# A change to a kernel

A Trainium2 kernel in Tile for eight cores. Each change is traced through the code before it is run; then its result is given, and at the end why.

## The inputs

From the reference program:

~~~python
kernel_name = 'mk_adj_ffn_d1_adj_r2_58df77'
~~~

The reference program's inputs, by name, type and shape, before any split over the cores:

~~~text
x: bfloat16 [3327, 256]
adj: bfloat16 [3327, 3327]
L0_gnn_W: bfloat16 [4, 64, 64]
L0_gnn_V: bfloat16 [4, 2, 64, 1]
L0_gnn_enc_bn_gamma: bfloat16 [256]
L0_gnn_enc_bn_beta: bfloat16 [256]
L0_gnn_enc_mlp_W: bfloat16 [256, 256]
L0_gnn_enc_mlp_b: bfloat16 [256]
L0_gnn_enc_mlp_bn_gamma: bfloat16 [256]
L0_gnn_enc_mlp_bn_beta: bfloat16 [256]
L0_gnn_dec_mlp_W: bfloat16 [256, 256]
L0_gnn_dec_mlp_b: bfloat16 [256]
L0_gnn_dec_mlp_bn_gamma: bfloat16 [256]
L0_gnn_dec_mlp_bn_beta: bfloat16 [256]
L0_ffn_Wg: bfloat16 [256, 8]
L0_ffn_bg: bfloat16 [8]
L0_ffn_W1: bfloat16 [8, 256, 1024]
L0_ffn_b1: bfloat16 [8, 1024]
L0_ffn_W2: bfloat16 [8, 1024, 256]
L0_ffn_b2: bfloat16 [8, 256]
~~~

## The kernel

This version passes the check below.

~~~python
import concourse.bass as bass
import concourse.tile as tile
from concourse import mybir
dt = mybir.dt
ALU = mybir.AluOpType
AF = mybir.ActivationFunctionType
BF, F32 = dt.bfloat16, dt.float32
N, F, H = 3327, 256, 4
NT = 26
L = 416
E = 8
FF = 1024
GROUPS = [list(range(8))]
ITS = [(0, 128), (128, 128), (256, 128), (384, 32)]
def input_shard_spec():
    return {}
def kernel(tc, ins, outs):
    nc = tc.nc
    V, S, G, T = nc.vector, nc.scalar, nc.gpsimd, nc.tensor
    out = outs[0]
    pid = nc.partition_id()
    i0 = pid * 384
    c0 = nc.s_assert_within(3072 + 32 * pid - (pid // 4), 3072, 3295,
                            skip_runtime_bounds_check_because="pid is in range(8)")
    x, adj = ins["x"], ins["adj"]
    from contextlib import ExitStack
    es = ExitStack()
    with es:
        es.enter_context(nc.allow_low_precision(reason="bf16 intermediates"))
        cst = es.enter_context(tc.sbuf_pool(name="cst", bufs=1))
        sm = es.enter_context(tc.sbuf_pool(name="sm", bufs=1))
        big = es.enter_context(tc.sbuf_pool(name="big", bufs=1))
        W1 = big.tile([128, E, 2, FF], BF, name="W1")
        Pg = tc.tile_pool(name="Pp", bufs=1, side="right")
        Pp = Pg.__enter__()
        P = Pp.tile([128, NT, H, L], BF, name="P")
        W2a = big.tile([128, 4, 8, F], BF, name="W2a")
        XA = [big.tile([128, NT, 128], BF, name=f"XA{c}") for c in range(2)]
        p0 = tc.sbuf_pool(name="p0", bufs=1)
        p0p = p0.__enter__()
        p00 = tc.sbuf_pool(name="p00", bufs=1)
        p00p = p00.__enter__()
        xl = cst.tile([128, 4, F], BF, name="xl")
        nc.sync.dma_start(out=xl[:, 0:3, :], in_=x[bass.ds(i0, 384), :].rearrange("(k p) f -> p k f", p=128))
        nc.sync.dma_start(out=xl[0:32, 3, :], in_=x[bass.ds(c0, 32), :])
        def load_adj(a, b):
            nc.sync.dma_start_transpose(out=P[:, a:b, 0, 0:384], in_=adj[bass.ds(i0, 384), a * 128:b * 128])
            nc.sync.dma_start_transpose(out=P[:, a:b, 0, 384:416], in_=adj[bass.ds(c0, 32), a * 128:b * 128])
        Wn = p0p.tile([128, 2, 64], BF, name="Wn")
        nc.scalar.dma_start(out=Wn[:], in_=ins["L0_gnn_W"].rearrange("(c r) d e -> (r d) c e", r=2))
        Vr = p00p.tile([128, 2, 2, 64], BF, name="Vr")
        Vv = ins["L0_gnn_V"].rearrange("(c r) w e o -> r c w (e o)", r=2)
        for r in range(2):
            nc.scalar.dma_start(out=Vr[64 * r:64 * r + 64], in_=Vv[r].unsqueeze(0).to_broadcast([64, 2, 2, 64]))
        names = ["enc_bn_gamma", "enc_bn_beta", "enc_mlp_b", "enc_mlp_bn_gamma", "enc_mlp_bn_beta",
                 "dec_mlp_b", "dec_mlp_bn_gamma", "dec_mlp_bn_beta"]
        rows = p0p.tile([128, 128], BF, name="rows")
        We = p0p.tile([128, 2, F], BF, name="We")
        Wd = p0p.tile([128, 2, F], BF, name="Wd")
        Wg = cst.tile([128, 2, E], BF, name="Wg")
        bgb = cst.tile([128, E], BF, name="bgb")
        b2 = cst.tile([E, F], BF, name="b2")
        ident = cst.tile([128, 128], BF, name="ident")
        inv256 = p0p.tile([128, 128], BF, name="inv256")
        Wf = p00p.tile([128, 2, 8], F32, name="Wf")
        Wbd = p0p.tile([128, 2, 128], BF, name="Wbd")
        zero = p0p.tile([128, 128], BF, name="zero")
        i256 = cst.tile([128, 1], BF, name="i256")
        mhalf = cst.tile([128, 32], F32, name="mhalf")
        ones1 = cst.tile([128, 1], BF, name="ones1")
        flags = cst.tile([128, 8], F32, name="flags")
        cnt = cst.tile([128, 1], F32, name="cnt")
        stl = sm.tile([128, 4, 6], F32, name="stl")
        mvl = sm.tile([128, 4, 2], F32, name="mvl")
        warm = sm.tile([128, 4], F32, name="warm")
        warmb = cst.tile([128, L], BF, name="warmb")
        V.memset(warmb[:], 0.0)
        def rsqrt(dst, src_var, eps):
            V.tensor_scalar(dst, src_var, eps, None, ALU.add)
            G.tensor_tensor(dst, dst, mhalf[:, 0:dst.shape[1]], op=ALU.pow)
        with tc.psum_pool(name="acc", bufs=1) as accp:
            acc = [accp.tile([128, 512], F32, name=f"acc{c}") for c in range(2)]
            sums = accp.tile([128, 4, H], F32, name="sums")
            ps = tc.psum_pool(name="ps", bufs=2)
            psp = ps.__enter__()
            order = tc.manual_schedule(engines={nc.tensor.engine, nc.vector.engine, nc.scalar.engine})
            order.__enter__()
            G.memset(ident[:], 0.0)
            G.affine_select(out=ident[:], in_=ident[:], compare_op=ALU.not_equal, fill=1.0,
                            base=0, pattern=[[-1, 128]], channel_multiplier=1)
            G.memset(Wbd[:], 0.0)
            V.memset(Wf[:], 0.0)
            V.memset(inv256[:], 1.0 / 256)
            V.memset(mvl[:], 1.0)
            V.memset(zero[:], 0.0)
            G.memset(i256[:], 1.0 / 256)
            G.memset(mhalf[:], -0.5)
            G.memset(ones1[:], 1.0)
            V.memset(flags[:], 1.0)
            V.memset(flags[:, 4:5], 0.0)
            V.memset(rows[:], 0.0)
            V.memset(warm[:], 0.0)
            for c in range(2):
                for r in range(2):
                    q = slice(64 * r, 64 * r + 64)
                    G.tensor_copy(Wbd[q, c, r * 64:r * 64 + 64], Wn[q, c, :])
            prod = p00p.tile([128, 2, 2, 64], F32, name="prod")
            wvf = p00p.tile([128, 2, 2], F32, name="wvf")
            for w in range(2):
                V.tensor_tensor(prod[:, :, w, :], Wn[:], Vr[:, :, w, :], op=ALU.mult)
            V.reduce_sum(wvf[:], prod[:], axis=mybir.AxisListType.X)
            for r in range(2):
                for c in range(2):
                    q = slice(64 * r, 64 * r + 64)
                    V.tensor_copy(Wf[q, c, 2 * c + r:8:4], wvf[q, c, :])
            Wfb = p00p.tile([128, 2, 8], BF, name="Wfb")
            V.tensor_copy(Wfb[:], Wf[:])
            xlT = cst.tile([128, 2, L], BF, name="xlT")
            tpl = [psp.tile([128, 512], BF, name=f"tpl{c}", tag="a") for c in range(2)]
            for c in range(2):
                for k, (l0, n) in enumerate(ITS):
                    T.transpose(tpl[c][:, l0:l0 + n], xl[:n, k, c * 128:(c + 1) * 128], ident[:n, :n])
                S.copy(xlT[:, c, :], tpl[c][:, 0:L])
            mwf = psp.tile([128, 8], F32, name="mwf", tag="b")
            for c in range(2):
                T.matmul(mwf[:], lhsT=inv256[:], rhs=Wfb[:, c, :], start=(c == 0), stop=(c == 1))
            for k, (l0, n) in enumerate(ITS):
                V.bn_stats(stl[:n, k, :], xl[:n, k, :])
            for k, (l0, n) in enumerate(ITS):
                V.bn_aggr(mvl[:n, k, :], stl[:n, k, :])
            rsl = sm.tile([128, 4], F32, name="rsl")
            tml = sm.tile([128, 4], F32, name="tml")
            V.tensor_scalar(tml[:], mvl[:, :, 1], 1e-5, None, ALU.add)
            S.sqrt(tml[:], tml[:])
            S.activation(warm[:], warm[:], AF.Tanh)
            Wfc = p00p.tile([128, 2, 2, 8], BF, name="Wfc")
            V.tensor_tensor(Wf[:], Wf[:], mwf[:].unsqueeze(1).to_broadcast([128, 2, 8]), op=ALU.subtract)
            V.tensor_copy(Wfc[:, 0], Wf[:])
            V.tensor_tensor(Wfc[:, 1], Wf[:], Wfc[:, 0], op=ALU.subtract)
            V.reciprocal(rsl[:], tml[:])
            fps = psp.tile([128, 4, 8], F32, name="fps", tag="b")
            for k, (l0, n) in enumerate(ITS):
                for i in range(4):
                    T.matmul(fps[:n, k, :], lhsT=xlT[:, i // 2, l0:l0 + n], rhs=Wfc[:, i % 2, i // 2, :],
                             start=(i == 0), stop=(i == 3))
            mw = psp.tile([128, F], F32, name="mw", tag="b")
            for c in range(2):
                T.matmul(mw[:, c * 128:c * 128 + 128], lhsT=inv256[:], rhs=Wbd[:, c, :], start=True, stop=True)
            fl = sm.tile([128, 2, 4, H], F32, name="fl")
            f1h = sm.tile([128, 4, H], BF, name="f1h")
            kn = ((slice(0, 3), 128), (slice(3, 4), 32))
            for kk, n in kn:
                V.tensor_tensor(fl[:n, 1, kk, :], fps[:n, kk, 4:8],
                                rsl[:n, kk].unsqueeze(2).to_broadcast([n, kk.stop - kk.start, H]), op=ALU.mult)
            F2 = sm.tile([128, NT, H], F32, name="F2")
            F2c = sm.tile([32, 8, H], F32, name="F2c")
            with tc.collective(replica_groups=GROUPS, shared_outs=[F2[:, 0:24, :], F2c[:]], sems=1) as cc:
                (r1,) = cc.sems
                i1 = cc.remote_dma_broadcast_einops(F2[:, 0:24, :], fl[:, 1, 0:3, :], remote_sem=r1, repeat="R p k f -> S p (R k) f")
                i1 += cc.remote_dma_broadcast_einops(F2c[:], fl[0:32, 1, 3, :], remote_sem=r1, repeat="R p f -> S p R f")
                cc.wait_inc(r1, i1, acquire=[F2[:, 0:24, :], F2c[:]])
            for kk, n in kn:
                V.tensor_tensor(f1h[:n, kk, :], fps[:n, kk, 0:4],
                                rsl[:n, kk].unsqueeze(2).to_broadcast([n, kk.stop - kk.start, H]), op=ALU.mult)
            F1b = p0p.tile([128, H, L], BF, name="F1b")
            for h in range(H):
                f1p = psp.tile([128, L], F32, name="f1p", tag="a")
                for k, (l0, n) in enumerate(ITS):
                    T.matmul(f1p[:, l0:l0 + n], lhsT=f1h[:n, k, h:h + 1].to_broadcast([n, 128]), rhs=ident[:n, :n],
                             start=True, stop=True)
                (S.copy if h % 2 else V.tensor_copy)(F1b[:, h, :], f1p[:])
            load_adj(0, 4)
            load_adj(4, 10)
            load_adj(10, 25)
            nc.sync.dma_start_transpose(out=P[:, 25:26, 0, 0:384], in_=adj[bass.ds(i0, 384), 3199:3327])
            nc.sync.dma_start_transpose(out=P[:, 25:26, 0, 384:416], in_=adj[bass.ds(c0, 32), 3199:3327])
            mws = p0p.tile([128, F], F32, name="mws")
            Wcf = p0p.tile([128, 2, F], F32, name="Wcf")
            Wcen = p0p.tile([128, 2, 2, F], BF, name="Wcen")
            S.copy(mws[:], mw[:])
            for c in range(2):
                o = slice(128 - c * 128, 256 - c * 128)
                q = slice(c * 128, c * 128 + 128)
                S.mul(Wcf[:, c, o], mws[:, o], -1.0)
                G.tensor_tensor(Wcf[:, c, q], Wbd[:, c, :], mws[:, q], op=ALU.subtract)
            XwL = p0p.tile([128, 2, 4, 128], BF, name="XwL")
            def emit_xw(k):
                l0, n = ITS[k]
                xw = psp.tile([128, F], F32, name="xw", tag="b")
                for i in range(4):
                    T.matmul(xw[:n, :], lhsT=xlT[:, i // 2, l0:l0 + n], rhs=Wcen[:, i % 2, i // 2, :],
                             start=(i == 0), stop=(i == 3))
                V.tensor_scalar(XwL[:n, :, k, :], xw[:n, :].rearrange("p (c f) -> p c f", c=2), rsl[:n, k:k + 1], None, ALU.mult)
            p00.__exit__(None, None, None)
            up = tc.sbuf_pool(name="up", bufs=3)
            upp = up.__enter__()
            Us = {}
            def emit_u(t):
                U = Us[t] = upp.tile([128, H, L], BF, name="U")
                for h in range(H):
                    V.tensor_scalar(U[:, h, :], F1b[:, h, :], F2[:, t, h:h + 1], None, ALU.add)
                S.activation(U[:], U[:], AF.Tanh, scale=0.5)
            def emit_exp(t):
                S.activation(Us[t][:], Us[t][:], AF.Exp, scale=0.5)
            def emit_mask(t):
                U = Us.pop(t)
                if t == 25:
                    G.memset(P[0:1, 25, 0, :], 0.0)
                V.tensor_tensor(P[:, t, 1:4], U[:, 1:4], P[:, t, 0:1, :].to_broadcast([128, 3, L]), op=ALU.mult)
                V.tensor_tensor(P[:, t, 0], U[:, 0], P[:, t, 0, :], op=ALU.mult)
            def emit_pe(t):
                for h in range(H):
                    c, r = h // 2, (h % 2) * 64
                    T.matmul(acc[c][r:r + 64, 0:L], lhsT=XA[c][:, t, r:r + 64], rhs=P[:, t, h, :],
                             start=(t == 0), stop=(t == NT - 1))
                for k, (l0, n) in enumerate(ITS):
                    for h in range(H):
                        T.matmul(sums[:n, k, h:h + 1], lhsT=P[:, t, h, l0:l0 + n], rhs=ones1[:],
                                 start=False, stop=(t == NT - 1), skip_group_check=True)
            for c in range(2):
                S.copy(Wcen[:, 0, c], Wcf[:, c, :])
            emit_u(0)
            for c in range(2):
                V.tensor_tensor(Wcen[:, 1, c], Wcf[:, c, :], Wcen[:, 0, c], op=ALU.subtract)
            emit_xw(0)
            emit_xw(1)
            emit_u(1)
            emit_exp(0)
            emit_xw(2)
            emit_xw(3)
            emit_u(2)
            emit_exp(1)
            XwC = [p0p.tile([32, 8, 128], BF, name=f"XwC{c}") for c in range(2)]
            with tc.collective(replica_groups=GROUPS, shared_outs=[XA[c][:, 0:24, :] for c in range(2)] +
                               [XwC[c][:] for c in range(2)], sems=1) as cc:
                (r2,) = cc.sems
                i2 = 0
                for c in range(2):
                    i2 += cc.remote_dma_broadcast_einops(XA[c][:, 0:24, :], XwL[:, c, 0:3, :], remote_sem=r2, repeat="R p k f -> S p (R k) f")
                    i2 += cc.remote_dma_broadcast_einops(XwC[c][:], XwL[0:32, c, 3, :], remote_sem=r2, repeat="R p f -> S p R f")
                cc.wait_inc(r2, i2, acquire=[XA[c][:, 0:24, :] for c in range(2)] + [XwC[c][:] for c in range(2)])
            for R in range(8):
                q = 32 * (R % 4)
                G.tensor_copy(F2[q:q + 32, 24 + R // 4, :], F2c[:, R, :])
                for c in range(2):
                    G.tensor_copy(XA[c][q:q + 32, 24 + R // 4, :], XwC[c][:, R, :])
            for i, n in enumerate(names):
                nc.sync.dma_start(out=rows[2 * i:2 * i + 2, :], in_=ins["L0_gnn_" + n][:].rearrange("(a b) -> a b", b=128))
            nc.sync.dma_start(out=rows[64:128, :], in_=ins["L0_ffn_b1"][:, :].rearrange("e (a b) -> (e a) b", b=128))
            nc.sync.dma_start(out=We[:], in_=ins["L0_gnn_enc_mlp_W"][:, :].rearrange("(a p) f -> p a f", p=128))
            nc.sync.dma_start(out=Wd[:], in_=ins["L0_gnn_dec_mlp_W"][:, :].rearrange("(a p) f -> p a f", p=128))
            nc.sync.dma_start(out=Wg[:], in_=ins["L0_ffn_Wg"][:, :].rearrange("(a p) f -> p a f", p=128))
            nc.sync.dma_start(out=bgb[:], in_=ins["L0_ffn_bg"][:].unsqueeze(0).to_broadcast([128, E]))
            nc.sync.dma_start(out=b2[:], in_=ins["L0_ffn_b2"][:, :])
            prm = cst.tile([128, 128], F32, name="prm")
            nb = cst.tile([128, 4], F32, name="nb")
            WbdT = cst.tile([128, 2, 128], BF, name="WbdT")
            WeT = cst.tile([128, 2, F], BF, name="WeT")
            WdT = cst.tile([128, 2, F], BF, name="WdT")
            Wgb = sm.tile([128, 2, E], F32, name="Wgb")
            Wgc = cst.tile([128, 2, 2, E], BF, name="Wgc")
            zs = sm.tile([128, 2], F32, name="zs")
            benc = sm.tile([128, 2], F32, name="benc")
            cen = sm.tile([128, 2], F32, name="cen")
            by0 = sm.tile([128, 2], F32, name="by0")
            eps5 = cst.tile([128, 1], F32, name="eps5")
            eps6 = cst.tile([128, 1], F32, name="eps6")
            G.memset(eps5[:], 1e-5)
            G.memset(eps6[:], 1e-6)
            def par(n, c):
                i = 2 * names.index(n) + c
                return prm[:, i:i + 1]
            def par2(n):
                i = 2 * names.index(n)
                return prm[:, i:i + 2]
            def prep0():
                V.tensor_copy(cnt[:], flags[:, bass.ds(pid, 1)])
                tp2 = psp.tile([128, 128], BF, name="tp2", tag="a")
                T.transpose(tp2[:], rows[:], ident[:])
                V.tensor_copy(prm[:], tp2[:])
                V.tensor_scalar(nb[:, 2:4], par2("dec_mlp_b"), -1.0, None, ALU.mult)
            def prep1():
                tp = psp.tile([128, 256], BF, name="tp", tag="a")
                for c in range(2):
                    T.transpose(tp[:, c * 128:(c + 1) * 128], Wbd[:, c, :], ident[:])
                V.tensor_copy(WbdT[:].rearrange("p a b -> p (a b)"), tp[:, 0:256])
            def prep2(src, dst):
                tp3 = psp.tile([128, 2, F], BF, name="tp3", tag="a")
                for a in range(2):
                    for c in range(2):
                        T.transpose(tp3[:, c, a * 128:(a + 1) * 128], src[:, a, c * 128:(c + 1) * 128], ident[:])
                V.tensor_copy(dst[:], tp3[:])
            def prep3():
                be1b = sm.tile([128, 2], BF, name="be1b")
                V.tensor_copy(be1b[:], par2("enc_bn_beta"))
                zb = psp.tile([128, 2], F32, name="zb", tag="a")
                for m in range(2):
                    for c in range(2):
                        T.matmul(zb[:, m:m + 1], lhsT=WeT[:, c, m * 128:(m + 1) * 128], rhs=be1b[:, c:c + 1],
                                 start=(c == 0), stop=(c == 1))
                V.tensor_tensor(benc[:], zb[:], par2("enc_mlp_b"), op=ALU.add)
                V.tensor_scalar(nb[:, 0:2], benc[:], -1.0, None, ALU.mult)
                V.tensor_scalar(cen[:], nb[:, 0:2], 0.0, None, ALU.max)
                V.tensor_scalar(zs[:], benc[:], 0.0, None, ALU.min)
                S.activation(zs[:], zs[:], AF.Exp)
            def prep4():
                V.tensor_tensor(cen[:], cen[:], zs[:], op=ALU.add)
                be2b = sm.tile([128, 2], BF, name="be2b")
                V.tensor_copy(be2b[:], par2("enc_mlp_bn_beta"))
                by = psp.tile([128, 2], F32, name="by", tag="a")
                for c in range(2):
                    T.matmul(by[:, c:c + 1], lhsT=WbdT[:, c, :], rhs=be2b[:, c:c + 1], start=True, stop=True)
                V.tensor_copy(by0[:], by[:])
            def prep5():
                mg = psp.tile([128, E], F32, name="mg", tag="a")
                for c in range(2):
                    T.matmul(mg[:], lhsT=inv256[:], rhs=Wg[:, c, :], start=(c == 0), stop=(c == 1))
                V.tensor_tensor(Wgb[:], Wg[:], mg[:].unsqueeze(1).to_broadcast([128, 2, E]), op=ALU.subtract)
                V.tensor_copy(Wgc[:, 0], Wgb[:])
                V.tensor_tensor(Wgc[:, 1], Wgb[:], Wgc[:, 0], op=ALU.subtract)
            preps = {12: prep0, 13: prep1, 14: lambda: prep2(We, WeT), 15: lambda: prep2(Wd, WdT), 16: prep3, 18: prep4, 19: prep5}
            T.matmul(sums[:].rearrange("p a b -> p (a b)"), lhsT=zero[:], rhs=zero[:, 0:16], start=True, stop=False,
                     skip_group_check=True)
            for t in range(NT):
                if 8 <= t < 24:
                    e = (t - 8) // 2
                    if t % 2 == 0:
                        G.tensor_copy(W1[0:1, e, 0, 0:1], P[0:1, t - 1, 0, 0:1])
                        nc.sync.dma_start(out=W1[:, e], in_=ins["L0_ffn_W1"][e].rearrange("(c p) f -> p c f", p=128))
                    elif e < 4:
                        G.tensor_copy(W2a[0:1, e, 0, 0:1], P[0:1, t - 1, 0, 0:1])
                        nc.sync.dma_start(out=W2a[:, e], in_=ins["L0_ffn_W2"][e].rearrange("(m p) f -> p m f", p=128))
                emit_mask(t)
                if t + 3 < NT:
                    emit_u(t + 3)
                if t + 2 < NT:
                    emit_exp(t + 2)
                if t in preps:
                    preps[t]()
                emit_pe(t)
            order.__exit__(None, None, None)
            up.__exit__(None, None, None)
            rec = sm.tile([128, 4, H], F32, name="rec")
            V.memset(rec[:], 1.0)
            V.tensor_scalar(rec[:, 0:3, :], sums[:, 0:3, :], 1e-30, None, ALU.max)
            V.tensor_scalar(rec[0:32, 3, :], sums[0:32, 3, :], 1e-30, None, ALU.max)
            V.reciprocal(rec[:], rec[:])
            rech = sm.tile([128, 2, 4, H], BF, name="rech")
            V.tensor_copy(rech[:, 0], rec[:])
            V.tensor_tensor(rech[:, 1], rec[:], rech[:, 0], op=ALU.subtract)
            Rb = cst.tile([128, 2, L], F32, name="Rb")
            XaT = cst.tile([128, 2, L], F32, name="XaT", tag="hf", bufs=1)
            for c in range(2):
                rbp = psp.tile([128, L], F32, name="rbp", tag="b")
                for k, (l0, n) in enumerate(ITS):
                    for r in range(2):
                        for w in range(2):
                            T.matmul(rbp[64 * r:64 * r + 64, l0:l0 + n],
                                     lhsT=rech[:n, w, k, 2 * c + r:2 * c + r + 1].to_broadcast([n, 64]),
                                     rhs=ident[:n, :n], start=(w == 0), stop=(w == 1))
                S.copy(Rb[:, c, :], rbp[:])
                V.tensor_tensor(XaT[:, c, :], acc[c][:, 0:L], Rb[:, c, :], op=ALU.mult)
            ps.__exit__(None, None, None)
        p0.__exit__(None, None, None)
        late = es.enter_context(tc.sbuf_pool(name="late", bufs=1))
        ps2 = es.enter_context(tc.psum_pool(name="ps2", bufs=1))
        order = tc.manual_schedule(engines={nc.tensor.engine, nc.vector.engine, nc.scalar.engine})
        order.__enter__()
        def keep_warm(n, tag):
            junk = ps2.tile([128, 512], F32, name="junk", tag=tag)
            for _ in range(n):
                T.matmul(junk[:, 0:L], lhsT=ident[:], rhs=warmb[:], start=True, stop=True)
        def load_table(func):
            S.activation(warm[:], warm[:], func)
        def bn_local(st, src, c):
            V.bn_stats(st[:, c, 0:6], src[:, 0:384])
            V.bn_stats(st[:, c, 6:12], src[:, 385:416])
            V.tensor_copy(st[:, c, 13:14], src[:, 384:385])
        def bn_tile(tagn):
            st = sm.tile([128, 2, 15], F32, name="st" + tagn)
            V.memset(st[:, :, 12:15], 0.0)
            for c in range(2):
                V.tensor_copy(st[:, c, 12:13], cnt[:])
            return st
        def bn_exchange(st, tagn):
            al = sm.tile([128, 2, 8, 15], F32, name="al" + tagn)
            with tc.collective(replica_groups=GROUPS, shared_outs=[al[:]], sems=1) as cc:
                (recv,) = cc.sems
                inc = cc.remote_dma_broadcast_einops(al[:], st[:], remote_sem=recv, repeat="R p c f -> S p c R f")
                cc.wait_inc(recv, inc, acquire=[al[:]])
            return al
        def bn_coeffs(al, gname, tagn, on_act):
            mvv = sm.tile([128, 2, 2], F32, name="mvv" + tagn)
            for c in range(2):
                V.bn_aggr(mvv[:, c, :], al[:, c].rearrange("p r f -> p (r f)"))
            sc = sm.tile([128, 2], F32, name="sc" + tagn)
            if on_act:
                S.activation(sc[:], mvv[:, :, 1], AF.Sqrt, bias=eps6[:])
                V.reciprocal(sc[:], sc[:])
            else:
                rsqrt(sc[:], mvv[:, :, 1], 1e-6)
            V.tensor_tensor(sc[:], sc[:], par2(gname), op=ALU.mult)
            return sc, mvv[:, :, 0]
        def bn_mean(sc, mv, tagn):
            sm_ = sm.tile([128, 2], F32, name="smn" + tagn)
            V.tensor_tensor(sm_[:], sc[:], mv, op=ALU.mult)
            return sm_
        def matvec(WT, xb, mps, c):
            for m in range(2):
                for mp in mps[m]:
                    T.matmul(mp[:], lhsT=WT[:, c, m * 128:(m + 1) * 128], rhs=xb[:, c, :], start=(c == 0), stop=(c == 1))
        def two_banks(tag, bufs):
            return [ps2.tile([128, L], F32, name="zz", tag=tag, bufs=bufs) for _ in range(2)]
        def exps(z, bias):
            ex = late.tile([128, L], F32, name="ex", tag="ex", bufs=2)
            S.activation(ex[:], z, AF.Exp, bias=bias)
            return ex
        st1 = bn_tile("1")
        st2_ = bn_tile("2")
        st3 = bn_tile("3")
        load_table(AF.Sqrt)
        for c in range(2):
            bn_local(st1, XaT[:, c, :], c)
        keep_warm(13, "gacc1")
        al1 = bn_exchange(st1, "1")
        sc1, mv1 = bn_coeffs(al1, "enc_bn_gamma", "1", True)
        load_table(AF.Exp)
        ncp = sm.tile([128, 2], F32, name="ncp")
        Xn = late.tile([128, 2, L], BF, name="Xn", tag="xb", bufs=2)
        Xr = late.tile([128, 2, L], F32, name="Xr", tag="xr", bufs=1)
        zz = [two_banks("mp", 4) for m in range(2)]
        for c in range(2):
            V.tensor_scalar(Xn[:, c, :], XaT[:, c, :], mv1[:, c:c + 1], sc1[:, c:c + 1], ALU.subtract, ALU.mult)
            matvec(WeT, Xn, zz, c)
        sm1 = bn_mean(sc1, mv1, "1")
        V.scalar_tensor_tensor(ncp[:], cen[:], -1.0, sm1[:], ALU.mult, ALU.subtract)
        for c in range(2):
            V.tensor_scalar(Xr[:, c, :], XaT[:, c, :], sc1[:, c:c + 1], ncp[:, c:c + 1], ALU.mult, ALU.add)
        keep_warm(4, "gacc1")
        exx = [exps(zz[m][0][:], benc[:, m:m + 1]) for m in range(2)]
        h2b = late.tile([128, 2, L], BF, name="h2b")
        hN = late.tile([128, 2, 4, 128], BF, name="hN")
        for c in range(2):
            rr = late.tile([128, L], F32, name="rr", tag="rr", bufs=2)
            V.scalar_tensor_tensor(rr[:], zz[c][1][:], nb[:, c:c + 1], Xr[:, c, :], ALU.max, ALU.add)
            V.scalar_tensor_tensor(h2b[:, c, :], exx[c][:], 1.0, rr[:], ALU.min, ALU.add)
            tn = ps2.tile([128, 4, 128], BF, name="tn", tag="tn", bufs=2)
            for k, (l0, n) in enumerate(ITS):
                T.transpose(tn[:n, k, :], h2b[:, c, l0:l0 + n], ident[:])
            if c == 0:
                S.copy(hN[:, c, 0, :], tn[:, 0, :])
                S.copy(hN[:, c, 1:3, :], tn[:, 1:3, :])
            else:
                S.copy(hN[:, c, 0:3, :], tn[:, 0:3, :])
            S.copy(hN[0:32, c, 3, :], tn[0:32, 3, :])
            if c == 0:
                keep_warm(2, "gacc1")
        keep_warm(3, "gacc1")
        hC = [late.tile([32, 8, 128], BF, name=f"hC{c}") for c in range(2)]
        XAv = [XA[c][:, 0:24, :].rearrange("p (r k) f -> p r k f", k=3) for c in range(2)]
        with tc.collective(replica_groups=GROUPS, shared_outs=[XA[c][:, 0:24, :] for c in range(2)] + [hC[c][:] for c in range(2)], sems=3) as cc:
            s0, s1, s2 = cc.sems
            i0_ = cc.remote_dma_broadcast_einops(XAv[0][:, :, 0, :], hN[:, 0, 0, :], remote_sem=s0, repeat="R p f -> S p R f")
            i1_ = cc.remote_dma_broadcast_einops(XAv[0][:, :, 1:3, :], hN[:, 0, 1:3, :], remote_sem=s1, repeat="R p k f -> S p R k f")
            i1_ += cc.remote_dma_broadcast_einops(hC[0][:], hN[0:32, 0, 3, :], remote_sem=s1, repeat="R p f -> S p R f")
            i2_ = cc.remote_dma_broadcast_einops(XA[1][:, 0:24, :], hN[:, 1, 0:3, :], remote_sem=s2, repeat="R p k f -> S p (R k) f")
            i2_ += cc.remote_dma_broadcast_einops(hC[1][:], hN[0:32, 1, 3, :], remote_sem=s2, repeat="R p f -> S p R f")
            cc.wait_inc(s0, i0_, acquire=[XAv[0][:, :, 0, :]])
            cc.wait_inc(s1, i1_, acquire=[XAv[0][:, :, 1:3, :], hC[0][:]])
            cc.wait_inc(s2, i2_, acquire=[XA[1][:, 0:24, :], hC[1][:]])
        for c in range(2):
            bn_local(st2_, h2b[:, c, :], c)
        al2 = bn_exchange(st2_, "2")
        gacc = [ps2.tile([128, 512], F32, name=f"gacc{c}", tag=f"gacc{c}") for c in range(2)]
        for c in range(2):
            for R in range(8):
                q = 32 * (R % 4)
                V.tensor_copy(XA[c][q:q + 32, 24 + R // 4, :], hC[c][:, R, :])
        def attend(c, ts, first, last):
            for t in ts:
                for r in (0, 64):
                    T.matmul(gacc[c][r:r + 64, 0:L], lhsT=XA[c][:, t, r:r + 64], rhs=P[:, t, 2 * c + r // 64, :],
                             start=(first and t == ts[0]), stop=(last and t == ts[-1]))
        attend(0, list(range(0, 24, 3)), True, False)
        attend(0, list(range(1, 24, 3)) + list(range(2, 24, 3)) + [24, 25], False, True)
        sc2, mv2 = bn_coeffs(al2, "enc_mlp_bn_gamma", "2", False)
        sm2 = bn_mean(sc2, mv2, "2")
        sm2b = sm.tile([128, 2, 2], BF, name="sm2b")
        V.tensor_copy(sm2b[:, :, 0], sm2[:])
        V.tensor_tensor(sm2b[:, :, 1], sm2[:], sm2b[:, :, 0], op=ALU.subtract)
        byp = ps2.tile([128, 2], F32, name="byp", tag="tn", bufs=2)
        byc = sm.tile([128, 3, 2], F32, name="bycs")
        Gn = late.tile([128, 2, L], BF, name="Gn", tag="xb", bufs=2)
        Yr = late.tile([128, 2, L], F32, name="Yr", tag="xr", bufs=1)
        Yc = late.tile([128, 2, L], BF, name="Yc", tag="xb", bufs=2)
        yps = {}
        def norm(c):
            V.scalar_tensor_tensor(Gn[:, c, :], gacc[c][:, 0:L], sc2[:, c:c + 1], Rb[:, c, :], ALU.mult, ALU.mult)
        def heads(c):
            yps[c] = two_banks("tn", 2)
            for yp in yps[c]:
                T.matmul(yp[:], lhsT=WbdT[:, c, :], rhs=Gn[:, c, :], start=True, stop=True)
        def head_elu(c):
            ex = exps(yps[c][1][:], byc[:, 0, c:c + 1])
            rr = late.tile([128, L], F32, name="rr", tag="rr", bufs=2)
            V.tensor_scalar(rr[:], yps[c][0][:], byc[:, 1, c:c + 1], byc[:, 2, c:c + 1], ALU.max, ALU.add)
            V.scalar_tensor_tensor(Yc[:, c, :], ex[:], 1.0, rr[:], ALU.min, ALU.add)
            V.scalar_tensor_tensor(Yr[:, c, :], ex[:], 1.0, rr[:], ALU.min, ALU.add)
        norm(0)
        attend(1, list(range(0, 13)), True, False)
        for c in range(2):
            for w in range(2):
                T.matmul(byp[:, c:c + 1], lhsT=WbdT[:, c, :], rhs=sm2b[:, c, w:w + 1], start=(w == 0), stop=(w == 1))
        V.tensor_tensor(byc[:, 0, :], by0[:], byp[:], op=ALU.subtract)
        V.tensor_scalar(byc[:, 1, :], byc[:, 0, :], -1.0, None, ALU.mult)
        V.tensor_scalar(byc[:, 2, :], byc[:, 0, :], -1.0, None, ALU.add)
        heads(0)
        head_elu(0)
        attend(1, list(range(13, 23)), False, False)
        zz = [two_banks("mp", 4) for m in range(2)]
        matvec(WdT, Yc, zz, 0)
        attend(1, list(range(23, 26)), False, True)
        norm(1)
        keep_warm(3, "gacc0")
        heads(1)
        keep_warm(6, "gacc0")
        head_elu(1)
        matvec(WdT, Yc, zz, 1)
        keep_warm(34, "gacc0")
        exx = [exps(zz[m][0][:], par("dec_mlp_b", m)) for m in range(2)]
        load_table(AF.Sqrt)
        h3 = cst.tile([128, 2, L], F32, name="h3", tag="hf", bufs=1)
        rrs = [late.tile([128, L], F32, name="rr", tag="rr", bufs=2) for c in range(2)]
        for c in range(2):
            V.scalar_tensor_tensor(rrs[c][:], zz[c][1][:], nb[:, 2 + c:3 + c], Yr[:, c, :], ALU.max, ALU.add)
        for c in range(2):
            V.scalar_tensor_tensor(h3[:, c, :], exx[c][:], 1.0, rrs[c][:], ALU.min, ALU.add)
        for c in range(2):
            bn_local(st3, h3[:, c, :], c)
        al3 = bn_exchange(st3, "3")
        sc3, mv3 = bn_coeffs(al3, "dec_mlp_bn_gamma", "3", True)
        sm3 = bn_mean(sc3, mv3, "3")
        sh3 = sm.tile([128, 2], F32, name="sh3")
        V.tensor_tensor(sh3[:], par2("dec_mlp_bn_beta"), sm3[:], op=ALU.subtract)
        Pg.__exit__(None, None, None)
        ff = es.enter_context(tc.tile_pool(name="ff", bufs=1, side="right"))
        TG = ((0, 256, (0, 1)), (256, 160, (2, 3)))
        x2 = ff.tile([128, 2, L], F32, name="x2")
        x2h = ff.tile([128, 2, L], BF, name="x2h")
        x2l = ff.tile([128, 2, L], BF, name="x2l")
        sq = ff.tile([128, 2, L], BF, name="sq")
        xfT = ff.tile([128, 2, L], BF, name="xfT")
        cT = ff.tile([E, L], BF, name="cT")
        cb = ff.tile([128, E, L], BF, name="cb")
        W2b = ff.tile([128, 4, 8, F], BF, name="W2b")
        def prepare(g):
            t0, tn_, ks = TG[g]
            sl = slice(t0, t0 + tn_)
            parts = ((slice(0, 2), 128),) if g == 0 else ((slice(0, 1), 128), (slice(1, 2), 32))
            loc = [(j, ITS[k][0], ITS[k][1]) for j, k in enumerate(ks)]
            for c in range(2):
                V.scalar_tensor_tensor(x2[:, c, sl], h3[:, c, sl], sc3[:, c:c + 1], xlT[:, c, sl], ALU.mult, ALU.add)
                S.activation(sq[:, c, sl], x2[:, c, sl], AF.Square, bias=sh3[:, c:c + 1])
                V.tensor_scalar(x2h[:, c, sl], x2[:, c, sl], sh3[:, c:c + 1], None, ALU.add)
            yield
            mq = ps2.tile([128, 2, 2], F32, name="mq", tag="tn", bufs=2)
            if g:
                V.memset(mq[:], 1.0)
            for i, src in enumerate((x2h, sq)):
                for j, l0, n in loc:
                    for c in range(2):
                        T.matmul(mq[:n, i, j:j + 1], lhsT=src[:, c, l0:l0 + n], rhs=i256[:], start=(c == 0), stop=(c == 1))
            for c in range(2):
                V.scalar_tensor_tensor(x2l[:, c, sl], x2[:, c, sl], sh3[:, c:c + 1], x2h[:, c, sl], ALU.add, ALU.subtract)
            mean = sm.tile([128, 2], F32, name=f"mean{g}")
            var = sm.tile([128, 2], F32, name=f"var{g}")
            rm = sm.tile([128, 2, 2], F32, name=f"rm{g}")
            V.tensor_copy(mean[:], mq[:, 0, :])
            V.tensor_tensor(var[:], mean[:], mean[:], op=ALU.mult)
            V.tensor_tensor(var[:], mq[:, 1, :], var[:], op=ALU.subtract)
            if g == 0:
                S.activation(rm[:, 0, :], var[:], AF.Sqrt, bias=eps5[:])
                load_table(AF.Exp)
            else:
                rsqrt(rm[:, 0, :], var[:], 1e-5)
            lgp = ps2.tile([128, 2, E], F32, name="lgp", tag="tn", bufs=2)
            for j, l0, n in loc:
                for c in range(2):
                    for i, (a, w) in enumerate(((x2h, 0), (x2h, 1), (x2l, 0))):
                        T.matmul(lgp[:n, j, :], lhsT=a[:, c, l0:l0 + n], rhs=Wgc[:, w, c, :],
                                 start=(c == 0 and i == 0), stop=(c == 1 and i == 2))
            yield
            if g == 0:
                V.reciprocal(rm[:, 0, :], rm[:, 0, :])
            rmh = sm.tile([128, 2, 2, 2], BF, name=f"rmh{g}")
            V.tensor_copy(rmh[:, 0, 0], rm[:, 0])
            V.tensor_tensor(rm[:, 1, :], rm[:, 0, :], mean[:], op=ALU.mult)
            V.tensor_tensor(rmh[:, 1, 0], rm[:, 0], rmh[:, 0, 0], op=ALU.subtract)
            V.tensor_copy(rmh[:, 0, 1], rm[:, 1])
            lg = sm.tile([128, 2, E], F32, name=f"lg{g}")
            top = sm.tile([128, 2, E], F32, name=f"top{g}")
            comb = sm.tile([128, 2, E], F32, name=f"comb{g}")
            msk = sm.tile([128, 2, E], F32, name=f"msk{g}")
            if g:
                V.memset(lg[:], 0.0)
            for kk, n in parts:
                nk = kk.stop - kk.start
                V.tensor_tensor(lg[:n, kk, :], lgp[:n, kk, :], rm[:n, 0, kk].unsqueeze(2).to_broadcast([n, nk, E]), op=ALU.mult)
            V.tensor_tensor(rmh[:, 1, 1], rm[:, 1], rmh[:, 0, 1], op=ALU.subtract)
            for kk, n in parts:
                nk = kk.stop - kk.start
                V.tensor_tensor(lg[:n, kk, :], lg[:n, kk, :], bgb[:n, :].unsqueeze(1).to_broadcast([n, nk, E]), op=ALU.add)
            yield
            rmp = [ps2.tile([128, 256], F32, name=f"rmp{i}", tag=("mp", "tn")[g], bufs=(4, 2)[g]) for i in range(2)]
            for i in range(2):
                for j, l0, n in loc:
                    for w in range(2):
                        T.matmul(rmp[i][:, l0 - t0:l0 - t0 + n], lhsT=rmh[:n, w, i, j:j + 1].to_broadcast([n, 128]), rhs=ident[:n, :n],
                                 start=(w == 0), stop=(w == 1))
            xts = []
            for c in range(2):
                xt = ff.tile([128, 256], F32, name="xt", bufs=2)
                V.scalar_tensor_tensor(xt[:, :tn_], x2[:, c, sl], sh3[:, c:c + 1], rmp[0][:, :tn_], ALU.add, ALU.mult)
                V.max(out=top[:, c, :], in_=lg[:, c, :])
                xts.append(xt)
            V.tensor_tensor(comb[:], lg[:], top[:, :, 0:1].to_broadcast([128, 2, E]), op=ALU.subtract)
            S.activation(comb[:], comb[:], AF.Exp)
            for c in range(2):
                V.tensor_tensor(xfT[:, c, sl], xts[c][:, :tn_], rmp[1][:, :tn_], op=ALU.subtract)
            V.tensor_tensor(msk[:], lg[:], top[:, :, 1:2].to_broadcast([128, 2, E]), op=ALU.is_ge)
            V.tensor_tensor(comb[:], comb[:], msk[:], op=ALU.mult)
            den = sm.tile([128, 2], F32, name=f"den{g}")
            V.reduce_sum(den[:], comb[:], axis=mybir.AxisListType.X)
            V.reciprocal(den[:], den[:])
            combb = sm.tile([128, 2, E], BF, name=f"combb{g}")
            V.tensor_tensor(combb[:], comb[:], den[:].unsqueeze(2).to_broadcast([128, 2, E]), op=ALU.mult)
            yield
            for e in range(E):
                cbp = ps2.tile([128, 256], F32, name="cbp", tag="tn", bufs=2)
                for j, l0, n in loc:
                    T.matmul(cbp[:, l0 - t0:l0 - t0 + n], lhsT=combb[:n, j, e:e + 1].to_broadcast([n, 128]), rhs=ident[:n, :n],
                             start=True, stop=True)
                S.copy(cb[:, e, t0:t0 + tn_], cbp[:, :tn_])
                yield
            tn = ps2.tile([E, 256], BF, name="tn3", tag="tn", bufs=2)
            for j, l0, n in loc:
                T.transpose(tn[:, l0 - t0:l0 - t0 + n], combb[:n, j, :], ident[:n, :n])
            S.copy(cT[:, t0:t0 + tn_], tn[:, :tn_])
            yield
        gA, gB = prepare(0), prepare(1)
        for step in range(4):
            next(gA)
            if step >= 2:
                keep_warm((5, 7)[step - 2], "gacc0")
        for e in range(4):
            G.tensor_copy(W2b[0:1, e, 0, 0:1], x2h[0:1, 1, 0:1])
            nc.sync.dma_start(out=W2b[:, e], in_=ins["L0_ffn_W2"][4 + e].rearrange("(m p) f -> p m f", p=128))
        ob = ff.tile([128, 4, F], BF, name="ob")
        oA = ff.tile([128, 16, F], BF, name="oA")
        oB = ff.tile([128, 8, F], BF, name="oB")
        oC = ff.tile([32, 8, F], BF, name="oC")
        ys = []
        def emit_out(g):
            t0, tn_, ks = TG[g]
            y = ys[g]
            oT = ff.tile([128, 2, 256], BF, name="oT", bufs=2)
            for c in range(2):
                V.scalar_tensor_tensor(oT[:, c, :tn_], x2[:, c, t0:t0 + tn_], sh3[:, c:c + 1], y[:, c, :tn_], ALU.add, ALU.add)
            for j, k in enumerate(ks):
                l0, n = ITS[k]
                tnp = ps2.tile([128, F], BF, name="tno", tag="tn", bufs=2)
                for c in range(2):
                    T.transpose(tnp[:n, c * 128:(c + 1) * 128], oT[:, c, l0 - t0:l0 - t0 + n], ident[:])
                (S.copy if j else V.tensor_copy)(ob[:n, k, :], tnp[:n, :])
            if g == 0:
                with tc.collective(replica_groups=GROUPS, shared_outs=[oA[:]], sems=1) as cc:
                    inc1 = cc.remote_dma_broadcast_einops(oA[:], ob[:, 0:2, :], remote_sem=cc.sems[0], repeat="R p k f -> S p (R k) f")
                    cc.wait_inc(cc.sems[0], inc1, acquire=[oA[:]])
                nc.sync.dma_start(out=out[0:3072, :].rearrange("(r k p) f -> k p r f", k=3, p=128)[0], in_=oA[:, 0:16:2, :])
                nc.sync.dma_start(out=out[0:3072, :].rearrange("(r k p) f -> k p r f", k=3, p=128)[1], in_=oA[:, 1:16:2, :])
            else:
                with tc.collective(replica_groups=GROUPS, shared_outs=[oB[:], oC[:]], sems=1) as cc:
                    inc1 = cc.remote_dma_broadcast_einops(oB[:], ob[:, 2, :], remote_sem=cc.sems[0], repeat="R p f -> S p R f")
                    inc1 += cc.remote_dma_broadcast_einops(oC[:], ob[0:32, 3, :], remote_sem=cc.sems[0], repeat="R p f -> S p R f")
                    cc.wait_inc(cc.sems[0], inc1, acquire=[oB[:], oC[:]])
                nc.sync.dma_start(out=out[0:3072, :].rearrange("(r k p) f -> k p r f", k=3, p=128)[2], in_=oB[:])
                nc.scalar.dma_start(out=out[3072:3200, :].rearrange("(r p) f -> p r f", p=32), in_=oC[:, 0:4, :])
                nc.scalar.dma_start(out=out[3200:3231, :], in_=oC[1:32, 4, :])
                nc.scalar.dma_start(out=out[3231:3327, :].rearrange("(r p) f -> p r f", p=32), in_=oC[:, 5:8, :])
        for g, (t0, tn_, ks) in enumerate(TG):
            y = ps2.tile([128, 2, 256], F32, name=f"y{g}", tag=f"gacc{g}")
            ys.append(y)
            pend, raw = [], []
            def down(item, last):
                e, m, hT = item
                for c in range(2):
                    T.matmul(y[:, c, :tn_], lhsT=(W2a if e < 4 else W2b)[:, e % 4, m, c * 128:(c + 1) * 128], rhs=hT[:, :tn_],
                             start=(e == 0 and m == 0 and c == 0), stop=last, skip_group_check=True)
            for i in range(64):
                e, m = i // 8, i % 8
                up_ = ps2.tile([128, 256], F32, name="up_", tag="mp", bufs=4)
                for c in range(2):
                    T.matmul(up_[:, :tn_], lhsT=W1[:, e, c, m * 128:(m + 1) * 128], rhs=xfT[:, c, t0:t0 + tn_], start=(c == 0), stop=(c == 1))
                b1c = prm[:, 64 + i:65 + i]
                hr = ff.tile([128, 256], BF, name="hr", bufs=6)
                if i % 4 == 3 and (g or i >= 32):
                    V.tensor_scalar(hr[:, :tn_], up_[:, :tn_], b1c, 0.0, ALU.add, ALU.max)
                else:
                    S.activation(hr[:, :tn_], up_[:, :tn_], AF.Relu, bias=b1c)
                raw.append((e, m, hr))
                if g == 0 and (i in (2, 3) or (i % 4 == 1 and i > 4)):
                    next(gA, None)
                while raw and (g or i > 1):
                    e_, m_, h_ = raw.pop(0)
                    hT = ff.tile([128, 256], BF, name="hT", bufs=8)
                    V.tensor_tensor(hT[:, :tn_], h_[:, :tn_], cb[:, e_, t0:t0 + tn_], op=ALU.mult)
                    pend.append((e_, m_, hT))
                if len(pend) > 5:
                    down(pend.pop(0), False)
                if g == 0 and i >= 12 and i % 4 == 0:
                    next(gB, None)
                if g == 1 and i == 8:
                    emit_out(0)
                if i == 60:
                    for c in range(2):
                        T.matmul(y[:, c, :tn_], lhsT=b2[:, c * 128:(c + 1) * 128], rhs=cT[:, t0:t0 + tn_], start=False, stop=False,
                                 skip_group_check=True)
            while pend:
                it = pend.pop(0)
                down(it, not pend)
        emit_out(1)
        order.__exit__(None, None, None)
~~~

## The check

Each version is built for the chip and then run in the instruction-level simulator with its race detector on. The run must end, and the outputs must be finite and agree with the reference within bounds. A version can fail by a data race, a semaphore race, a deadlock, NaN or inf, wrong values, a read of memory that it has not written, or a refusal by the build. The simulator fills memory that was never written with NaN and refuses most reads of bytes that still belong to an earlier tile. Tile gives a tile its slot at its first write; tiles of one tag take their slots in the order in which the code first writes them, while other ready work may be reordered; a deadlock over slots is found when the kernel is built.

## Change 1, to the kernel above

~~~diff
--- before.py
+++ after.py
@@ -560,6 +560,8 @@
             loc = [(j, ITS[k][0], ITS[k][1]) for j, k in enumerate(ks)]
             for c in range(2):
                 V.scalar_tensor_tensor(x2[:, c, sl], h3[:, c, sl], sc3[:, c:c + 1], xlT[:, c, sl], ALU.mult, ALU.add)
+            yield
+            for c in range(2):
                 S.activation(sq[:, c, sl], x2[:, c, sl], AF.Square, bias=sh3[:, c:c + 1])
                 V.tensor_scalar(x2h[:, c, sl], x2[:, c, sl], sh3[:, c:c + 1], None, ALU.add)
             yield
@@ -570,6 +572,7 @@
                 for j, l0, n in loc:
                     for c in range(2):
                         T.matmul(mq[:n, i, j:j + 1], lhsT=src[:, c, l0:l0 + n], rhs=i256[:], start=(c == 0), stop=(c == 1))
+            yield
             for c in range(2):
                 V.scalar_tensor_tensor(x2l[:, c, sl], x2[:, c, sl], sh3[:, c:c + 1], x2h[:, c, sl], ALU.add, ALU.subtract)
             mean = sm.tile([128, 2], F32, name=f"mean{g}")
@@ -583,6 +586,7 @@
                 load_table(AF.Exp)
             else:
                 rsqrt(rm[:, 0, :], var[:], 1e-5)
+            yield
             lgp = ps2.tile([128, 2, E], F32, name="lgp", tag="tn", bufs=2)
             for j, l0, n in loc:
                 for c in range(2):
@@ -617,6 +621,7 @@
                     for w in range(2):
                         T.matmul(rmp[i][:, l0 - t0:l0 - t0 + n], lhsT=rmh[:n, w, i, j:j + 1].to_broadcast([n, 128]), rhs=ident[:n, :n],
                                  start=(w == 0), stop=(w == 1))
+            yield
             xts = []
             for c in range(2):
                 xt = ff.tile([128, 256], F32, name="xt", bufs=2)
@@ -625,6 +630,7 @@
                 xts.append(xt)
             V.tensor_tensor(comb[:], lg[:], top[:, :, 0:1].to_broadcast([128, 2, E]), op=ALU.subtract)
             S.activation(comb[:], comb[:], AF.Exp)
+            yield
             for c in range(2):
                 V.tensor_tensor(xfT[:, c, sl], xts[c][:, :tn_], rmp[1][:, :tn_], op=ALU.subtract)
             V.tensor_tensor(msk[:], lg[:], top[:, :, 1:2].to_broadcast([128, 2, E]), op=ALU.is_ge)
@@ -647,11 +653,11 @@
                 T.transpose(tn[:, l0 - t0:l0 - t0 + n], combb[:n, j, :], ident[:n, :n])
             S.copy(cT[:, t0:t0 + tn_], tn[:, :tn_])
             yield
-        gA, gB = prepare(0), prepare(1)
-        for step in range(4):
+        gA, gB, gO = prepare(0), prepare(1), None
+        for step in range(9):
             next(gA)
-            if step >= 2:
-                keep_warm((5, 7)[step - 2], "gacc0")
+            if step in (5, 7):
+                keep_warm(6, "gacc0")
         for e in range(4):
             G.tensor_copy(W2b[0:1, e, 0, 0:1], x2h[0:1, 1, 0:1])
             nc.sync.dma_start(out=W2b[:, e], in_=ins["L0_ffn_W2"][4 + e].rearrange("(m p) f -> p m f", p=128))
@@ -660,18 +666,27 @@
         oB = ff.tile([128, 8, F], BF, name="oB")
         oC = ff.tile([32, 8, F], BF, name="oC")
         ys = []
+        pend, raw = [], []
+        def down(item):
+            g, e, m, hT = item
+            tn_ = TG[g][1]
+            for c in range(2):
+                T.matmul(ys[g][:, c, :tn_], lhsT=(W2a if e < 4 else W2b)[:, e % 4, m, c * 128:(c + 1) * 128], rhs=hT[:, :tn_],
+                         start=(e == 0 and m == 0 and c == 0), stop=(e == 7 and m == 7), skip_group_check=True)
         def emit_out(g):
             t0, tn_, ks = TG[g]
             y = ys[g]
             oT = ff.tile([128, 2, 256], BF, name="oT", bufs=2)
             for c in range(2):
                 V.scalar_tensor_tensor(oT[:, c, :tn_], x2[:, c, t0:t0 + tn_], sh3[:, c:c + 1], y[:, c, :tn_], ALU.add, ALU.add)
+                yield
             for j, k in enumerate(ks):
                 l0, n = ITS[k]
                 tnp = ps2.tile([128, F], BF, name="tno", tag="tn", bufs=2)
                 for c in range(2):
                     T.transpose(tnp[:n, c * 128:(c + 1) * 128], oT[:, c, l0 - t0:l0 - t0 + n], ident[:])
                 (S.copy if j else V.tensor_copy)(ob[:n, k, :], tnp[:n, :])
+                yield
             if g == 0:
                 with tc.collective(replica_groups=GROUPS, shared_outs=[oA[:]], sems=1) as cc:
                     inc1 = cc.remote_dma_broadcast_einops(oA[:], ob[:, 0:2, :], remote_sem=cc.sems[0], repeat="R p k f -> S p (R k) f")
@@ -690,12 +705,7 @@
         for g, (t0, tn_, ks) in enumerate(TG):
             y = ps2.tile([128, 2, 256], F32, name=f"y{g}", tag=f"gacc{g}")
             ys.append(y)
-            pend, raw = [], []
-            def down(item, last):
-                e, m, hT = item
-                for c in range(2):
-                    T.matmul(y[:, c, :tn_], lhsT=(W2a if e < 4 else W2b)[:, e % 4, m, c * 128:(c + 1) * 128], rhs=hT[:, :tn_],
-                             start=(e == 0 and m == 0 and c == 0), stop=last, skip_group_check=True)
+            gO = emit_out(0)
             for i in range(64):
                 e, m = i // 8, i % 8
                 up_ = ps2.tile([128, 256], F32, name="up_", tag="mp", bufs=4)
@@ -714,19 +724,19 @@
                     e_, m_, h_ = raw.pop(0)
                     hT = ff.tile([128, 256], BF, name="hT", bufs=8)
                     V.tensor_tensor(hT[:, :tn_], h_[:, :tn_], cb[:, e_, t0:t0 + tn_], op=ALU.mult)
-                    pend.append((e_, m_, hT))
+                    pend.append((g, e_, m_, hT))
                 if len(pend) > 5:
-                    down(pend.pop(0), False)
-                if g == 0 and i >= 12 and i % 4 == 0:
+                    down(pend.pop(0))
+                if g == 0 and i >= 8 and i % 3 == 0:
                     next(gB, None)
-                if g == 1 and i == 8:
-                    emit_out(0)
+                if g == 1 and i >= 8 and i % 3 == 2:
+                    next(gO, None)
                 if i == 60:
                     for c in range(2):
                         T.matmul(y[:, c, :tn_], lhsT=b2[:, c * 128:(c + 1) * 128], rhs=cT[:, t0:t0 + tn_], start=False, stop=False,
                                  skip_group_check=True)
-            while pend:
-                it = pend.pop(0)
-                down(it, not pend)
-        emit_out(1)
+        while pend:
+            down(pend.pop(0))
+        for _ in emit_out(1):
+            pass
         order.__exit__(None, None, None)
~~~

### Trace

1. The diff, hunk by hunk.
 - Five of the first six hunks add a `yield` inside `prepare`, and one of them splits the `for c` loop so that `x2` is written apart from `sq`/`x2h`. The added yields come after `x2`, after the `mq` matmuls, after the `rsqrt`/`load_table` branch, after the `rmp` matmuls and after the `Exp` on `comb`. PSUM tags involved: "tn" (bufs=2), and "mp" (bufs=4) for the `rmp` of g=0.
 - The driver takes `range(9)` in place of 4, with `keep_warm(6, "gacc0")` at steps 5 and 7.
 - `pend`, `raw` and `down` move out of the g loop. Items now carry g, and `down` writes `ys[g]` with a computed stop.
 - `emit_out` becomes a generator with four yields ahead of its collective.
 - The loop: `gB` advances at `i >= 8 and i % 3 == 0`, `gO` at g=1 with `i % 3 == 2`, and the final drain comes after both groups.

2. Segment count of `prepare`. The yields now fall after: (1) `x2`, (2) `x2h`, (3) `mq` matmuls, (4) `rsqrt`, (5) `lgp` matmuls, (6) `lg`, (7) `rmp` matmuls, (8) `Exp`, (9) `combb`, (10–17) the eight `cbp`, (18) `tn3`. The old code had 4+8+1=13, and `range(4)` reached `combb`. `range(9)` also reaches `combb`, so `xfT` for g=0 and `combb` exist before the main loop.

3. Is `cb` in time for g=0? `gA` advances at i = 2, 3, 5, 9, 13, 17, 21, 25, 29: `cb` for e=0 to 7 at the first eight, `tn3` at 29. `hT` needs e=1 at i=8, e=2 at 16 and e=7 at 56. At i=2 `next(gA, None)` precedes the `while raw` drain, so e=0 is written before its use. This closes.

4. Does `gB` finish? It advances at i = 9, 12, ..., 63, which is 19 calls for 18 segments. Segment 18 falls at 60, and the call at 63 returns the default. `cb`, `xfT` and `cT` of g=1 are therefore issued before g=1 starts.

5. The moved `down`. After g=0 up to five items stay in `pend`. In g=1 each trip adds one and pops one, so the five old ones go by i=4, ahead of `gO` at i=8, which reads `y0`. `ys[g]` is looked up by the item's g, so they land in y0. The old items' `hT` tiles: at most six are pending with bufs=8, so a slot frees in order. `start` remains only on the first matmul of each y (c=0). The c=1 half is in the same bank with its bits cleared, so it overwrites first, as the Trainium skill's PSUM page states for a later group on disjoint columns. The b2 matmul at i=60 adds to the current y. This closes.

6. `emit_out` as a generator. For g=0 the created object is never advanced. At g=1 it advances at i = 8, 11, 14, 17, 20: two `oT` halves, two transposes, then the collective and the stores. Later calls return None. `tnp` is written and copied inside one segment, and `gB` is finished by then, so it never meets another long-lived "tn" tile. `for _ in emit_out(1)` runs all of the second. This closes.

7. Pre-loop slots. With only `gA` running, `mq` is alive from segment 3 to 4, `lgp` from 5 to 6, and `rmp` uses "mp" with four slots. `keep_warm` at steps 5 and 7 takes "gacc0", whose `gacc[0]` was last read by `norm(0)`. `y0` takes that tag afterwards. This closes.

8. "tn" slots while `gA` and `gB` interleave. The new yields let `gB`'s PSUM tiles live across trips, so the two slots are followed by hand.
 - i=15: `gB` segment 3 writes `mq`; it is held until segment 4 at i=18.
 - i=17: `gA` takes `cbp` for e=5. Two slots are in use, and `cbp` is freed by its own `S.copy`.
 - i=21: `gA` `cbp` for e=6 is copied out, then `gB` segment 5 writes `lgp`, held until i=24.
 - i=25: `gA` `cbp` for e=7, with no `gB` tile held.
 - i=27: `gB` segment 7 writes `rmp[0]` and `rmp[1]` with `tag=("mp", "tn")[g], bufs=(4, 2)[g]`, so both are "tn" for g=1. Both slots are now held.
 - i=29: `gA` reaches `tn = ps2.tile([E, 256], BF, name="tn3", tag="tn", bufs=2)` and `T.transpose(tn[...], combb..., ...)`. It needs a third "tn" tile.

9. Can one of the two be released before that transpose? `rmp[0]` is last read by `V.scalar_tensor_tensor(xt[:, :tn_], ..., rmp[0][:, :tn_], ...)` in segment 8, at i=30. `rmp[1]` is last read by `V.tensor_tensor(xfT[:, c, sl], xts[c][:, :tn_], rmp[1][:, :tn_], op=ALU.subtract)` in segment 9, at i=33. Both are written in the code after the transpose.

10. Could Vector run the `xt` instruction ahead while TensorE waits? `manual_schedule(engines={nc.tensor.engine, nc.vector.engine, nc.scalar.engine})` is open here, so these three keep the written order. On Vector, before `xt` stands the `hT` product of i=30: `V.tensor_tensor(hT[:, :tn_], h_[:, :tn_], cb[...])`. Its `h_` is `hr` of i=30, written by ScalarE (30 % 4 = 2 and i < 32), which reads `up_` of i=30. Those `up_` matmuls stand on TensorE behind the `tn3` transposes.
 The cycle: the transpose waits for a "tn" slot; the slot waits for `xt` on Vector; `xt` waits for `hT(30)`; that waits for `hr(30)`; that waits for `up_(30)`; that waits behind the transpose. ScalarE closes a second loop: `S.copy(cT...)` of i=29 stands ahead of `hr(30)`.

11. Does a change in slot order help? Tiles of one tag are first written in code order: `rmp[0]`, `rmp[1]`, then `tn3`. PSUM is full as well: gacc0, gacc1, four "mp" and two "tn" make eight banks, so no spare bank exists. In the former code the `rmp` matmuls and both readers were in one segment, so nothing held them while `gA` ran.

12. Other places: at i=30 to 33 `gA` is exhausted, so later `cbp` tiles of `gB` would be fine. The `xt` pair (bufs=2) of `gA` was read before the loop. No new SBUF tile is added, and no operand changes engine or memory.

13. Weighing. The slot cycle at g=0, i=29 follows from the trip numbers alone and holds on every schedule that keeps the written order of the three engines. Slots are settled when the kernel is built, so the failure is forecast there, before any value is computed. No race or wrong value was found ahead of it. The forecast is a deadlock over the "tn" slots.

Verdict before the run: it deadlocks (chance of passing: 4 in 100).

### Result

The version deadlocked.

~~~text
concourse.bass_interp.DeadlockException: Deadlock detected!
Tile tn3_2145 (needed by I-2146, InstMatmult from kernel.py::653) is waiting for a slot of tag 'tn' of pool 'ps2' (bufs=2); all of that tag's slots are held by rmp0_2121, rmp1_2122.
If the tiles on a line above must be live at the same time, raise bufs= for their tag or give some of them another tag.
Core 0, ins I-2147, InstMatmult from kernel.py::653 deadlocked waiting for instruction I-2146, InstMatmult from kernel.py::653 to start in instruction I-2147
Core 0, ins I-2148, InstTensorCopy from kernel.py::654 deadlocked waiting for instruction I-2147, InstMatmult from kernel.py::653 to complete in instruction I-2148
Core 0, ins I-2148, InstTensorCopy from kernel.py::654 deadlocked waiting for instruction I-2146, InstMatmult from kernel.py::653 to complete in instruction I-2148
Core 0, ins I-2151, InstMatmult from kernel.py::674 deadlocked waiting for instruction I-2147, InstMatmult from kernel.py::653 to start in instruction I-2151
Core 0, ins I-2152, InstMatmult from kernel.py::674 deadlocked waiting for instruction I-2151, InstMatmult from kernel.py::674 to start in instruction I-2152
Core 0, ins I-2154, InstMatmult from kernel.py::713 deadlocked waiting for instruction I-2152, InstMatmult from kernel.py::674 to start in instruction I-2154
Core 0, ins I-2155, InstMatmult from kernel.py::713 deadlocked waiting for instruction I-2154, InstMatmult from kernel.py::713 to start in instruction I-2155
Core 0, ins I-2157, InstActivation from kernel.py::719 deadlocked waiting for instruction I-2155, InstMatmult from kernel.py::713 to complete in instruction I-2157
Core 0, ins I-2157, InstActivation from kernel.py::719 deadlocked waiting for instruction I-2148, InstTensorCopy from kernel.py::654 to start in instruction I-2157
Core 0, ins I-2159, InstTensorTensor from kernel.py::726 deadlocked waiting for instruction I-2157, Inst
~~~

## Trying a fix

Step 8 found it: at i=29 of g=0 `tn3_2145` (needed by I-2146) wants a "tn" slot while `rmp0_2121` and `rmp1_2122` hold both. One repair is to take the last `gA` segment out of the window in which both slots are held, from i=27 to the `xt` read at i=30; i=26 is free. The message is cut.

~~~diff
--- before.py
+++ after.py
@@ -719,5 +719,5 @@
                     S.activation(hr[:, :tn_], up_[:, :tn_], AF.Relu, bias=b1c)
                 raw.append((e, m, hr))
-                if g == 0 and (i in (2, 3) or (i % 4 == 1 and i > 4)):
+                if g == 0 and (i in (2, 3, 26) or (i % 4 == 1 and i > 4)):
                     next(gA, None)
                 while raw and (g or i > 1):
~~~

`gA` now reaches `cbp` for e=7 at i=25 and `tn3` at i=26, after `lgp` was read at i=24 and before `rmp` is written at i=27. Its calls from i=29 on write nothing. No other "tn" tile is written until `rmp1` is read at i=33. No tile or slot is added, and all yields stay. The risk left is a second fault behind the deadlock, in the carried `down` items or the `emit_out` generator; recounting both finds none. Chance of passing: 87 in 100.

The patched version passed the check.

The run confirms that the early `tn3` removes the deadlock and that the moved `down` and the split `emit_out` close behind it; the patched version was not run on a chip. The patch cures the fault for the check and gives up nothing of the change: it only moves the last `gA` segment three trips earlier. Both "tn" slots are still held from i=27 to the `xt` read at i=30, so the cure rests on the trip numbers.

## Why change 1 failed

The rule comes from the kernel's `bufs=2` and the message: a third tile of a tag needs the last read of an earlier one, and under `manual_schedule` that read must not itself wait, as `xt` does here, behind the new tile's first write. Before the change the `rmp` matmuls and both readers stood in one segment, so no `gA` segment could fall between them.

On a chip. The build stops while the instructions are being ordered, so no program exists and nothing reaches a chip.

The trace in hindsight. The decisive step was 8, with 9 and 10 closing the cycle; all three hold. Recounted: 18 segments, 19 calls of `gB` from i=9 to i=63, nine writing calls of `gA`, and eight PSUM banks. The first result settles that `tn3` gets no slot at i=29. The patched version keeps the moved `down` and the split `emit_out`, and its pass shows that steps 5 and 6 close in the simulator.

To carry over. When a generator that is interleaved with another gains a `yield`, list by trip number every tile of a shared tag that is still unread at that point, and compare the count with `bufs` at the other generator's next first write, under the fixed engine order.
